# A change to a kernel

A Trainium2 kernel in raw Bass. Each change is traced through the code before it is run; then its result is given, and at the end why.

## The inputs

From the reference program:

~~~python
kernel_name = 'mk_xattn_ffn_d1_seqx_r8_5fa2e8'
~~~

The reference program's inputs, by name, type and shape:

~~~text
x: float32 [64, 64, 128]
ctx_1024: float32 [64, 64, 128]
L0_xattn_Wq: float32 [128, 128]
L0_xattn_bq: float32 [128]
L0_xattn_Wk: float32 [128, 128]
L0_xattn_bk: float32 [128]
L0_xattn_Wv: float32 [128, 128]
L0_xattn_bv: float32 [128]
L0_xattn_Wo: float32 [128, 128]
L0_xattn_bo: float32 [128]
L0_ffn_w1: float32 [512, 128]
L0_ffn_b1: float32 [512]
L0_ffn_w2: float32 [128, 512]
L0_ffn_b2: float32 [128]
~~~

## The kernel

This version passes the check below. Parts that the changes do not touch are left out, as marked.

~~~python
from contextlib import ExitStack
import concourse.bass as bass
from concourse import mybir
F32 = mybir.dt.float32
BF16 = mybir.dt.bfloat16
ALU = mybir.AluOpType
ACT = mybir.ActivationFunctionType
X = mybir.AxisListType.X
P = 128
HEADS, HD = 16, 8
SEQ = 64
PAIRS = HEADS // 2
HIDDEN = 512
MC = HIDDEN // P
CH = 512
BPC = CH // SEQ
TPC = CH // P
PARTS = 3
QB = SEQ // 32
MAGIC = 12582912.0
QP = 127.0
MIN_RANGE = 1e-6
EPS = 1e-5
SCALE = float(HD) ** -0.5
GROUP = 2
EARLY = {"ident": P, "wk": P, "wks": P, "wq": P, "wqs": P, "bk": 1, "bks": 1, "bq": 1, "bqs": 1,
         "cos": SEQ, "sin": SEQ, "wv": P}
LATE = {"wo": P, "bv": 1, "bo": P, "sel": P, "w1": HIDDEN, "b1": MC, "w2": HIDDEN, "b2": P}
# ... lines 29 to 34 left out
def build(nc, x, ctxT, early, late, out):
    tokens = x.shape[0]
    NCH = tokens // CH
    NT = tokens // P
    LOOPS = NCH // 2
    GPC = BPC // GROUP
    STEPS = 2 * GPC
    ROW = PAIRS * CH
    q_parts = nc.dram_tensor("q_parts", (NCH, 2, PARTS, HD, ROW), BF16, kind="Internal").ap()
    k_parts = nc.dram_tensor("k_parts", (NCH, 2, PARTS, HD, ROW), BF16, kind="Internal").ap()
    v_rows = nc.dram_tensor("v_rows", (tokens, P), F32, kind="Internal").ap()
    with ExitStack() as ctx:
        def sb(name, shape, dt=F32):
            return ctx.enter_context(nc.sbuf_tensor(name, shape, dt))
        def sem(name):
            return ctx.enter_context(nc.semaphore(name))
        def sem2(name):
            return [sem(f"{name}{u}") for u in range(2)]
        bank = [ctx.enter_context(nc.psum_tensor(f"bank{i}", [P, 512], F32)) for i in range(8)]
# ... lines 54 to 60 left out
        w_v, w_o, w1, w2, b1_sb, bv_sb = (param(n) for n in ("wv", "wo", "w1", "w2", "b1", "bv"))
        bo_bc, b2_bc, cos_sb, sin_sb, id_sb = (param(n) for n in ("bo", "b2", "cos", "sin", "ident"))
        sel_sb = param("sel")[0:2, :]
        w1q, w2q = sb("w1q", [P, HIDDEN], BF16), sb("w2q", [P, MC, P], BF16)
        b1s = sb("b1s", [P, MC])
        bv_bc, att_bias = sb("bv_bc", [P, P]), sb("att_bias", [P, P])
        id_bf, sel_bf = sb("id_bf", [P, P], BF16), sb("sel_bf", [2, P], BF16)
# ... lines 68 to 70 left out
        res = sb("res", [P, NT, P])
        xn2 = sb("xn2", [P, NT, P])
        stats = sb("stats", [P, 2 * TPC, 6])
        mv = sb("mv", [P, NT, 2])
        moments = sb("moments", [P, 2, 2])
        var2, rstd2 = sb("var2", [P, 2]), sb("rstd2", [P, 2])
        pool_gap, dve_gap = sb("pool_gap", [1, 1]), sb("dve_gap", [1, 1])
        eps_sb, zeros = sb("eps_sb", [P, 2]), sb("zeros", [GROUP * PAIRS * QB, 2, 32])
        var_eps, rstd = sb("var_eps", [P, NT]), sb("rstd", [P, NT])
        amax, amax1, amax_all = sb("amax", [P, NT]), sb("amax1", [P, 1]), sb("amax_all", [P, 1])
# ... lines 81 to 103 left out
        BLOCKS = GROUP * PAIRS * QB
        bmax = [sb(f"bmax{r}", [P, BLOCKS]) for r in range(2)]
        nmax = [sb(f"nmax{r}", [BLOCKS, 2, 32]) for r in range(2)]
        nmax_parts = [sb(f"nmax_parts{r}", [BLOCKS, 2, 2, 32], BF16) for r in range(2)]
        shift = [sb(f"shift{r}", [2, BLOCKS, 2, 32], BF16) for r in range(2)]
        probs = [sb(f"probs{r}", [P, GROUP, CH]) for r in range(2)]
        u_sb = [sb(f"u_sb{r}", [P, 2 * P]) for r in range(2)]
        rden = sb("rden", [P, PAIRS, 2])
        att = [sb(f"att{r}", [P, P]) for r in range(2)]
        attT = sb("attT", [P, P])
# ... lines 114 to 119 left out
        early_loaded, late_loaded = sem("early_loaded"), sem("late_loaded")
        x_loaded, c_loaded = sem2("x_loaded"), sem2("c_loaded")
        consts_ready, bias_psum, att_bias_ready = sem("consts_ready"), sem("bias_psum"), sem("att_bias_ready")
        bvbc_ready, k_zeroed, v_fixed = sem("bvbc_ready"), sem("k_zeroed"), sem("v_fixed")
# ... lines 124 to 127 left out
        xn_ready, xT_psum, xT_copied = sem("xn_ready"), sem("xT_psum"), sem("xT_copied")
        k_psum, q_psum, v_psum = sem("k_psum"), sem("q_psum"), sem("v_psum")
        v_copied, v_stored = sem("v_copied"), sem2("v_stored")
        roped_cos = [sem(f"roped_cos_{n}") for n in "kq"]
        roped_sin = [sem(f"roped_sin_{n}") for n in "kq"]
# ... lines 133 to 139 left out
        scores_done, bmax_done, bmaxT_done, nmax_done, nmax_hi, nmax_split = (
            sem("scores_done"), sem("bmax_done"), sem("bmaxT_done"), sem("nmax_done"),
            sem("nmax_hi"), sem("nmax_split"))
        shift_loaded = sem2("shift_loaded")
        shifted, exp_done, pv_done, u_copied, uT_done = (
            sem("shifted"), sem("exp_done"), sem("pv_done"), sem("u_copied"), sem("uT_done"))
        rden_ready, att_ready, attT_done, attT_copied, wo_done, bias_added, res_ready = (
            sem("rden_ready"), sem("att_ready"), sem("attT_done"), sem("attT_copied"),
            sem("wo_done"), sem("bias_added"), sem("res_ready"))
        raw_stats2, stats2_ready, eps2_added, rstd2_ready, xn2_ready = (
            sem("raw_stats2"), sem("stats2_ready"), sem("eps2_added"), sem("rstd2_ready"), sem("xn2_ready"))
        amax_ready, amax_bc, scale_step = sem("amax_ready"), sem("amax_bc"), sem("scale_step")
# ... lines 152 to 165 left out
        QK_LOADS = 8
        block = ctx.enter_context(nc.Block())
        LEAD_S, LEAD_MAX, LEAD_SHIFT, LEAD_PV, LEAD_TURN, LEAD_OUT, LEAD_NORM = 8, 7, 6, 5, 4, 3, 2
        def steps(eng, step):
            for t in range(-LEAD_S, 0):
                step(0, t, False)
            with eng.Fori(0, LOOPS - 1) as i:
                for t in range(STEPS):
                    step(i, t, False)
            for t in range(STEPS):
                step(LOOPS - 1, t, True)
        def chunks(eng, body, between=None):
            for u in range(2):
                body(0, u, False)
            with eng.Fori(1, LOOPS - 1) as i:
                for u in range(2):
                    body(i, u, False)
            if between is not None:
                between()
            for u in range(2):
                body(LOOPS - 1, u, True)
        def in_range(index, last):
            return index >= 0 and not (last and index >= STEPS)
        def value(eng, v):
            return v if isinstance(v, int) else eng.snap(v)
        def wait(eng, s, v):
            if not (isinstance(v, int) and v <= 0):
                eng.wait_ge(s, v)
        @block.sync
        def _(sp):
# ... lines 196 to 219 left out
            def load_qk(c, u, which):
                q, k = q_rows[u][:, :, :].rearrange("p j n -> p (j n)"), k_rows[u]
                loads = []
                for h in range(2):
                    row, more = h * 64, h * 64 + 2 * PARTS * HD
                    q_from = q_parts[c, h, :, :, :].rearrange("s d n -> (s d) n")
                    k_from = k_parts[c, h, :, :, :].rearrange("s d (j n) -> (s d) j n", j=PAIRS)
                    loads.append((q[row:more, :], q_from.unsqueeze(0).broadcast_to((2, PARTS * HD, ROW))))
                    loads.append((q[more:more + 16, :], q_from[0:16, :]))
                    loads.append((k[row:more, :, h, :], k_from[0:16, :, :].unsqueeze(0).broadcast_to((3, 16, PAIRS, CH))))
                    loads.append((k[more:more + 16, :, h, :], k_from[16:24, :, :].unsqueeze(0).broadcast_to((2, HD, PAIRS, CH))))
                for dst, src in loads[which * 4:which * 4 + 4]:
                    sp.dma_start(dst, src).then_inc(qk_loaded[u], 16)
            def load_v(batch, u):
                for h in range(2):
                    sp.dma_start(v_blk[u][h * 64:(h + 1) * 64, :, h, :],
                                 v_src[h, :, bass.ds(batch, BPC), :]).then_inc(v_loaded[u], 16)
            sp.wait_ge(v_psum, 1)
            sp.dma_start(cT[0], ctxT[:, 2 * CH:3 * CH]).then_inc(c_loaded[0], 16)
            for c in range(NCH):
                store(c)
                if c == 1:
                    sp.wait_ge(k_zeroed, 2)
                    sp.wait_ge(v_fixed, 4)
                if c in (1, 4):
                    u = c // 4
                    sp.wait_ge(parts_stored[0][u], 32)
                    sp.wait_ge(parts_stored[1][u], 32)
                    sp.wait_ge(v_stored[u], 16)
                if c in (1, 2, 4, 5):
                    load_qk(c // 4, c // 4, (c - 1) % 3)
                if c in (3, 6):
                    load_v((c // 3 - 1) * BPC, c // 3 - 1)
            def step(i, t, last):
                for which in range(2):
                    k = t + LEAD_SHIFT - 1 - which
                    if k >= 0 and k % GPC == GPC - 1 and not last:
                        chunk, count = value(sp, 2 * i + k // GPC + 2), value(sp, GROUP * (STEPS * i + k + 1))
                        sp.wait_ge(shifted, count)
                        load_qk(chunk, k // GPC % 2, which)
                k = t + LEAD_PV - 2
                if k >= 0 and k % GPC == GPC - 1 and not last:
                    batch, count = value(sp, (2 * i + k // GPC + 2) * BPC), value(sp, GROUP * (STEPS * i + k + 1))
                    sp.wait_ge(pv_done, count)
                    load_v(batch, k // GPC % 2)
                k = t + LEAD_MAX
                if in_range(k, last):
                    sp.wait_ge(nmax_split, STEPS * i + k + 1)
                    for h in range(2):
                        sp.dma_start(shift[k % 2][h:h + 1, :, :, :], nmax_parts[k % 2][:, h, :, :]).then_inc(shift_loaded[k % 2], 16)
            SP_FIRST = GPC - LEAD_SHIFT
            for t in range(-LEAD_S, SP_FIRST):
                step(0, t, False)
            for u in range(2):
                sp.wait_ge(v_stored[u], 16 * LOOPS)
# ... lines 275 to 287 left out
        def _(pe):
            pe.wait_ge(early_loaded, 16)
            def project(i, u, last):
                c = 2 * i + u
                pe.wait_ge(c_loaded[u], 16 * (i + 1))
                for m in range(2):
                    wait(pe, [roped_cos, roped_sin][m][0], c)
                    nc.tensor.matmul(bank[1 + m][:, :], w_qk[m], cT[u], start=True, stop=True).then_inc(k_psum, 1)
                pe.wait_ge(xn_ready, c + 1)
                wait(pe, xT_copied, c)
                for t in range(TPC):
                    mm = nc.tensor.transpose(bank[0][:, t * P:(t + 1) * P], xn[u][:, t, :], id_sb)
                mm.then_inc(xT_psum, 1)
                wait(pe, v_copied, c)
                for t in range(TPC):
                    mm = nc.tensor.matmul(bank[5][:, t * P:(t + 1) * P], cT[u][:, t * P:(t + 1) * P], w_v,
                                          start=True, stop=True)
                mm.then_inc(v_psum, 1)
                pe.wait_ge(xT_copied, c + 1)
                for m in range(2):
                    wait(pe, [roped_cos, roped_sin][m][1], c)
                    mm = nc.tensor.matmul(bank[3 + m][:, :], w_qk[2 + m], xT[u], start=True, stop=True)
                    mm.then_inc(q_psum, 1)
            def project_bias():
                pe.wait_ge(bvbc_ready, 1)
                nc.tensor.matmul(bank[7][:, 0:P], bv_bc[:, :], w_o, start=True, stop=True).then_inc(bias_psum, 1)
            chunks(pe, project, project_bias)
            pe.wait_ge(consts_ready, 1)
            for s in roped_cos + roped_sin + [xT_copied, v_copied]:
                pe.wait_ge(s, NCH)
            pe.wait_ge(att_bias_ready, 1)
            def weigh(i, k, e):
                u, b = k // GPC % 2, GROUP * (k % GPC) + e
                if b == 0:
                    pe.wait_ge(v_loaded[u], 32 * (i + k // STEPS + 1))
                pe.wait_ge(exp_done, GROUP * (STEPS * i + k) + e + 1)
                for j in range(PAIRS):
                    c, jj = j % 4, j // 4
                    mm = nc.tensor.matmul(bank[4][32 * c:32 * c + 32, jj * P + e * SEQ:jj * P + (e + 1) * SEQ],
                                          v_blk[u][:, b, :, :].rearrange("p x (d j) -> p (x d) j", j=PAIRS)[:, :, j],
                                          probs[k % 2][:, e, j * SEQ:(j + 1) * SEQ],
                                          start=True, stop=True, skip_group_check=True)
                mm.then_inc(pv_done, 1)
            def score(k, e, b0):
                u, b = k // GPC % 2, GROUP * (k % GPC) + e
                for j in range(PAIRS):
                    mm = nc.tensor.matmul(bank[b0 + e][:, j * SEQ:(j + 1) * SEQ],
                                          k_rows[u][:, j, :, :].rearrange("p h (k b) -> p (h k) b", b=BPC)[:, :, b],
                                          q_rows[u][:, j, b * SEQ:(b + 1) * SEQ],
                                          start=(j == 0), stop=True, skip_group_check=True)
                return mm
            def score_for_max(i, k, e):
                wait(pe, bmax_done, GROUP * (STEPS * i + k - 1) + e + 1)
                score(k, e, 0).then_inc(scores_done, 1)
            def step(i, t, last):
                k = t + LEAD_MAX
                if in_range(k, last):
                    g = STEPS * i + k
                    pe.wait_ge(bmax_done, GROUP * (g + 1))
                    wait(pe, nmax_hi, g)
                    nc.tensor.transpose(bank[5][0:BLOCKS, 0:P], bmax[k % 2][:, :], id_sb).then_inc(bmaxT_done, 1)
                k = t + LEAD_TURN
                if in_range(k, last):
                    g = STEPS * i + k
                    pe.wait_ge(u_copied, g + 1)
                    wait(pe, att_ready, g)
                    for jj in range(2):
                        mm = nc.tensor.transpose(bank[6][:, jj * P:(jj + 1) * P], u_sb[k % 2][:, jj * P:(jj + 1) * P], id_sb)
                    mm.then_inc(uT_done, 1)
                k = t + LEAD_OUT
                if in_range(k, last):
                    pe.wait_ge(attT_copied, STEPS * i + k + 1)
                    nc.tensor.matmul(bank[7][:, P:2 * P], attT[:, :], w_o, start=True, stop=True).then_inc(wo_done, 1)
                k = t + LEAD_PV
                if in_range(k, last):
                    weigh(i, k, 0)
                    weigh(i, k, 1)
                k = t + LEAD_S
                if in_range(k, last):
                    if k % GPC == 0:
                        pe.wait_ge(qk_loaded[k // GPC % 2], 16 * QK_LOADS * (i + k // STEPS + 1))
                    score_for_max(i, k, 0)
                    score_for_max(i, k, 1)
                k = t + LEAD_TURN
                if in_range(k, last):
                    g = STEPS * i + k
                    pe.wait_ge(att_ready, g + 1)
                    wait(pe, res_ready, g)
                    nc.tensor.transpose(bank[7][:, 0:P], att[k % 2][:, :], id_sb).then_inc(attT_done, 1)
                k = t + LEAD_SHIFT
                if in_range(k, last):
                    pe.wait_ge(shift_loaded[k % 2], 32 * (STEPS // 2 * i + k // 2 + 1))
                    for e in range(GROUP):
                        wait(pe, exp_done, GROUP * (STEPS * i + k - 1) + e + 1)
                        score(k, e, 2)
                        for part in range(2):
                            mm = nc.tensor.matmul(bank[2 + e][:, :], sel_bf[:, :],
                                                  shift[k % 2][:, e * PAIRS * QB:(e + 1) * PAIRS * QB, part, :],
                                                  start=False, stop=True, skip_group_check=True)
                        mm.then_inc(shifted, 1)
            steps(pe, step)
            pe.wait_ge(weights_quantized, 2)
            def up_turn(c, u, w):
                pe.wait_ge(xq_ready, c + 1)
                wait(pe, xqT_copied, w)
                for t in range(TPC):
                    mm = nc.tensor.transpose(bank[0][:, t * P // 2:(t + 1) * P // 2].bitcast(BF16),
                                             xq[u][:, t * P:(t + 1) * P], id_bf[:, :])
                mm.then_inc(xqT_psum, 1)
# ... lines 397 to 419 left out
        def _(act):
            def take_x(c, u):
                act.wait_ge(xT_psum, c + 1)
                wait(act, q_psum, 2 * c)
                nc.scalar.activation(xT[u], bank[0][:, :], ACT.Copy).then_inc(xT_copied, 1)
            def take_v(c, u, uses):
                act.wait_ge(v_psum, c + 1)
                wait(act, v_stored[u], 16 * uses)
                nc.scalar.activation(v_sb[u], bank[5][:, :].rearrange("p (t d) -> p t d", t=TPC), ACT.Copy).then_inc(v_copied, 1)
# ... lines 429 to 438 left out
                for n in range(2):
                    act.wait_ge(rest_ready[n], c + 1)
                    nc.scalar.activation(parts[n][u][:, 1, :], rest[n][u], ACT.Copy).then_inc(mid_ready[n], 1)
            take_x(0, 0)
            take_v(0, 0, 0)
            def to_bf16():
                act.wait_ge(late_loaded, 16)
                nc.scalar.activation(id_bf[:, :], id_sb, ACT.Copy)
                nc.scalar.activation(sel_bf[:, :], sel_sb, ACT.Copy).then_inc(consts_ready, 1)
            chunks(act, split, to_bf16)
            def step(i, t, last):
                k = t + LEAD_PV
                if in_range(k, last):
                    g = STEPS * i + k
                    act.wait_ge(pv_done, GROUP * (g + 1))
                    wait(act, uT_done, g - 1)
                    nc.scalar.activation(u_sb[k % 2][:, :], bank[4][:, 0:2 * P], ACT.Copy).then_inc(u_copied, 1)
                k = t + LEAD_TURN
                if in_range(k, last):
                    g = STEPS * i + k
                    act.wait_ge(attT_done, g + 1)
                    wait(act, wo_done, g)
                    nc.scalar.activation(attT[:, :], bank[7][:, 0:P], ACT.Copy).then_inc(attT_copied, 1)
                k = t + LEAD_SHIFT
                if in_range(k, last):
                    g = STEPS * i + k
                    for e in range(GROUP):
                        act.wait_ge(shifted, GROUP * g + e + 1)
                        wait(act, pv_done, GROUP * (g - 2) + e + 1)
                        nc.scalar.activation(probs[k % 2][:, e, :], bank[2 + e][:, :], ACT.Exp,
                                             scale=SCALE).then_inc(exp_done, 1)
            steps(act, step)
            def take_xqT(c, u):
                act.wait_ge(xqT_psum, c + 1)
                nc.scalar.activation(xqT[u][:, :], bank[0][:, 0:CH // 2].bitcast(BF16), ACT.Copy).then_inc(xqT_copied, 1)
# ... lines 474 to 490 left out
        def _(pool):
# ... lines 492 to 501 left out
            def rsqrt(c):
                tiles = slice(c * TPC, (c + 1) * TPC)
                pool.wait_ge(stats_ready, (c + 1) * TPC)
                nc.gpsimd.tensor_scalar(var_eps[:, tiles], mv[:, tiles, 1], EPS, None, ALU.add).then_inc(eps_added, 1)
                pool.wait_ge(eps_added, c + 1)
                nc.gpsimd.tensor_tensor(rstd[:, tiles], var_eps[:, tiles], neg_half[:, tiles], ALU.pow).then_inc(rstd_ready, 1)
            def split_rest(i, u, last):
                c = 2 * i + u
                for n in range(2):
                    pool.wait_ge(roped_cos[n], c + 1)
                    pool.wait_ge(roped_sin[n], c + 1)
                    wait(pool, lo_ready[n], c - 1)
                    nc.gpsimd.tensor_tensor(roped[n][u], by_cos[n][u], by_sin[n][u], ALU.add).then_inc(roped_ready[n], 1)
                for n in range(2):
                    pool.wait_ge(roped_ready[n], c + 1)
                    pool.wait_ge(hi_ready[n], c + 1)
                    nc.gpsimd.tensor_tensor(rest[n][u], roped[n][u], parts[n][u][:, 0, :],
                                            ALU.subtract).then_inc(rest_ready[n], 1)
                if isinstance(c, int) and c < 3:
                    for ahead in range(2 * c + 2, min(2 * c + 4, NCH)):
                        rsqrt(ahead)
# ... lines 523 to 527 left out
                rsqrt(ahead)
            pool.wait_ge(wmax_ready, 2)
            nc.gpsimd.partition_all_reduce(wmax_all[:, :], wmax[:, :], P, bass.bass_isa.ReduceOp.max).then_inc(wmax_bc, 1)
            with pool.Fori(1, LOOPS - 1) as i:
                for u in range(2):
                    split_rest(i, u, False)
            for u in range(2):
                split_rest(LOOPS - 1, u, True)
            pool.wait_ge(att_bias_ready, 1)
            def step(i, t, last):
                k = t + LEAD_MAX
                if in_range(k, last):
                    g, r = STEPS * i + k, k % 2
                    pool.wait_ge(nmax_done, g + 1)
                    m = nmax[r][:, :, :]
                    pool.wait_ge(nmax_hi, g + 1)
                    nc.gpsimd.tensor_tensor(nmax_parts[r][:, :, 1, :], m, nmax_parts[r][:, :, 0, :],
                                            ALU.subtract).then_inc(nmax_split, 1)
                k = t + LEAD_TURN
                if in_range(k, last):
                    tile = res[:, bass.ds(STEPS * i + k, 1), :].rearrange("p o d -> p (o d)")
                    nc.gpsimd.tensor_tensor(tile, tile, att_bias[:, :], ALU.add).then_inc(bias_added, 1)
                k = t + LEAD_OUT
                if in_range(k, last):
                    g, r = STEPS * i + k, k % 2
                    pool.wait_ge(stats2_ready, g + 1)
                    nc.gpsimd.tensor_tensor(var2[:, r:r + 1], moments[:, r, 1:2], eps_sb[:, 0:1], ALU.add).then_inc(eps2_added, 1)
                    pool.wait_ge(eps2_added, g + 1)
                    nc.gpsimd.tensor_tensor(rstd2[:, r:r + 1], var2[:, r:r + 1], neg_half[:, 0:1], ALU.pow).then_inc(rstd2_ready, 1)
            steps(pool, step)
            pool.wait_ge(amax_ready, 1)
            nc.gpsimd.partition_all_reduce(amax_all[:, :], amax1[:, :], P, bass.bass_isa.ReduceOp.max).then_inc(amax_bc, 1)
            pool.wait_ge(hmax_ready, 1)
# ... lines 561 to 567 left out
        def _(dve):
# ... lines 569 to 593 left out
            def tile_of(buf, g):
                return buf[:, bass.ds(g, 1), :].rearrange("p o d -> p (o d)")
# ... lines 596 to 614 left out
            def chunk(i, u, last):
                c = 2 * i + u
                if not last:
                    xnorm(c + 2, u)
                if not last or u == 0:
                    for n in range(2):
                        rope(c + 1, 1 - u, n, False)
                for n in range(2):
                    lows(c, u, n)
# ... lines 624 to 628 left out
            nc.vector.tensor_reduce(wmax[:, 0:1], w1, X, ALU.max, apply_absolute_value=True).then_inc(wmax_ready, 1)
            nc.vector.tensor_reduce(wmax[:, 1:2], w2, X, ALU.max, apply_absolute_value=True).then_inc(wmax_ready, 1)
            chunk(0, 1, False)
            dve.wait_ge(rstd_ready, NCH)
            with dve.Fori(1, LOOPS - 1) as i:
                for u in range(2):
                    chunk(i, u, False)
            dve.wait_ge(bias_psum, 1)
            nc.vector.tensor_tensor(att_bias[:, :], bank[7][:, 0:P], bo_bc, ALU.add).then_inc(att_bias_ready, 1)
            dve.wait_ge(wmax_bc, 1)
            nc.vector.tensor_scalar(wscale[:, :], wmax_all[:, :], MIN_RANGE, 1.0 / QP, ALU.max, ALU.mult).then_inc(wq_step, 1)
            dve.wait_ge(wq_step, 1)
            nc.vector.reciprocal(winv[:, :], wscale[:, :]).then_inc(wq_step, 1)
            dve.wait_ge(wq_step, 2)
            nc.vector.tensor_scalar(w1, w1, winv[:, 0:1], MAGIC, ALU.mult, ALU.add).then_inc(wq_step, 1)
            nc.vector.tensor_scalar(w2, w2, winv[:, 1:2], MAGIC, ALU.mult, ALU.add).then_inc(wq_step, 1)
            dve.wait_ge(wq_step, 4)
            nc.vector.tensor_scalar(w1q[:, :], w1, -MAGIC, None, ALU.add).then_inc(weights_quantized, 1)
            nc.vector.tensor_scalar(w2q[:, :, :].rearrange("p m n -> p (m n)"), w2, -MAGIC, None,
                                    ALU.add).then_inc(weights_quantized, 1)
            for u in range(2):
                chunk(LOOPS - 1, u, True)
            def block_max(i, k, e):
                g, r = STEPS * i + k, k % 2
                dve.wait_ge(scores_done, GROUP * g + e + 1)
                wait(dve, bmaxT_done, g - 1)
                nc.vector.tensor_reduce(bmax[r][:, e * PAIRS * QB:(e + 1) * PAIRS * QB],
                                        bank[e][:, :].rearrange("p (a q) -> p a q", q=32),
                                        X, ALU.max, apply_transpose=True).then_inc(bmax_done, 1)
            def step(i, t, last):
                k = t + LEAD_MAX
                if in_range(k, last):
                    g = STEPS * i + k
                    dve.wait_ge(bmaxT_done, g + 1)
                    wait(dve, nmax_split, g - 1)
                    nc.vector.tensor_reduce(nmax[k % 2][:, :, :],
                                            bank[5][0:BLOCKS, 0:P].rearrange("p (h k q) -> p h q k", h=2, k=2),
                                            X, ALU.max, negate=True).then_inc(nmax_done, 1)
                    wait(dve, shift_loaded[k % 2], 32 * (STEPS // 2 * i + k // 2))
                    nc.vector.tensor_reduce(nmax_parts[k % 2][:, :, 0, :],
                                            bank[5][0:BLOCKS, 0:P].rearrange("p (h k q) -> p h q k", h=2, k=2),
                                            X, ALU.max, negate=True).then_inc(nmax_hi, 1)
                k = t + LEAD_TURN
                if in_range(k, last):
                    g = STEPS * i + k
                    dve.wait_ge(uT_done, g + 1)
                    turned = bank[6][:, 0:2 * P].rearrange("p (j x d) -> p j x d", x=4, d=HD)
                    nc.vector.reciprocal(rden[:, :, :], turned[:, :, 2:4, 0]).then_inc(rden_ready, 1)
                    dve.wait_ge(rden_ready, g + 1)
                    wait(dve, attT_done, g - 1)
                    nc.vector.tensor_tensor(
                        att[k % 2][:, :].rearrange("p (j h d) -> p j h d", h=2, d=HD), turned[:, :, 0:2, :],
                        rden[:, :, :].unsqueeze(3).broadcast_to((P, PAIRS, 2, HD)), ALU.mult).then_inc(att_ready, 1)
                k = t + LEAD_OUT
                if in_range(k, last):
                    g = STEPS * i + k
                    dve.wait_ge(wo_done, g + 1)
                    dve.wait_ge(bias_added, g + 1)
                    nc.vector.tensor_tensor(tile_of(res, g), bank[7][:, P:2 * P], tile_of(res, g), ALU.add).then_inc(res_ready, 1)
                k = t + LEAD_OUT
                if in_range(k, last):
                    dve.wait_ge(res_ready, STEPS * i + k + 1)
                k = t + LEAD_NORM
                if in_range(k, last):
                    g, r = STEPS * i + k, k % 2
                    dve.wait_ge(rstd2_ready, g + 1)
                    nc.vector.tensor_scalar(tile_of(xn2, g), tile_of(res, g), moments[:, r, 0:1], rstd2[:, r:r + 1],
                                            ALU.subtract, ALU.mult).then_inc(xn2_ready, 1)
                k = t + LEAD_S
                if in_range(k, last):
                    block_max(i, k, 0)
                    block_max(i, k, 1)
                k = t + LEAD_OUT
                if in_range(k, last):
                    g, r = STEPS * i + k, k % 2
                    nc.vector.bn_stats(stats[:, r, :], tile_of(res, g)).then_inc(raw_stats2, 1)
                    dve.wait_ge(raw_stats2, g + 1)
                    nc.vector.memset(dve_gap[:, :], 0.0)
                    nc.vector.bn_aggr(moments[:, r, :], stats[:, r, :]).then_inc(stats2_ready, 1)
                k = t + LEAD_NORM
                if in_range(k, last):
                    g = STEPS * i + k
                    dve.wait_ge(xn2_ready, g + 1)
                    nc.vector.tensor_reduce(amax[:, bass.ds(g, 1)], tile_of(xn2, g), X, ALU.max,
                                            apply_absolute_value=True).then_inc(scale_step, 1)
            steps(dve, step)
            dve.wait_ge(scale_step, NT)
            nc.vector.tensor_reduce(amax1[:, :], amax[:, :], X, ALU.max).then_inc(amax_ready, 1)
            dve.wait_ge(amax_bc, 1)
# ... lines 718 to 766 left out
def kernel(**inputs):
# ... lines 768 to 770 left out
    def arr(name):
        return np.asarray(inputs[name])
    def swapped(a):
        return np.ascontiguousarray(a.reshape(HEADS, 2, HD // 2, *a.shape[1:])[:, ::-1].reshape(a.shape))
# ... lines 775 to 785 left out
    def table(a):
        return by_half(np.tile(a, (HEADS, 1)).astype(np.float32))
# ... lines 788 to 808 left out
    for name, a in data.items():
        a = np.ascontiguousarray(a)
        arrays[f"in_{name}"] = a
        args.append(nc.dram_tensor(f"in_{name}", a.shape, mybir.dt.from_np(a.dtype), kind="ExternalInput").ap())
    args.append(nc.dram_tensor("out_0", arrays["in_x"].shape, F32, kind="ExternalOutput").ap())
# ... lines 814 to 817 left out
~~~

## The check

Each version is built for the chip and then run in the instruction-level simulator with its race detector on. The run must end, and the outputs must be finite and agree with the reference within bounds. A version can fail by a data race, a semaphore race, a deadlock, NaN or inf, wrong values, a read of memory that it has not written, or a refusal by the build. The simulator fills memory that was never written with NaN and refuses most reads of bytes that still belong to an earlier tile. The race detector takes semaphore waits and drains, with what follows from them, as order. Queue order serves between TensorE's matmuls and transposes, except in the row-tile case below; on another engine it does not order a compute instruction's write after an earlier compute instruction's read, whatever the distance. It also counts as data races, when nothing orders them, two engines on one PSUM bank and 32-partition quadrant, reads included; two matmuls from different row tiles of one tiling mode into one bank and quadrant; and two Pool instructions in which different Q7 cores both read or both write the same 16 partitions, the cores being counted from each operand's start partition. A wait on an engine's compute instruction covers its earlier compute instructions. Most reads of SBUF or PSUM bytes last written under another tensor's name are refused, padding included.

## Change 1, to the kernel above

~~~diff
--- before.py
+++ after.py
@@ -166,22 +166,21 @@
         QK_LOADS = 8
         block = ctx.enter_context(nc.Block())
         LEAD_S, LEAD_MAX, LEAD_SHIFT, LEAD_PV, LEAD_TURN, LEAD_OUT, LEAD_NORM = 8, 7, 6, 5, 4, 3, 2
+        EARLY_STEPS = 2
         def steps(eng, step):
-            for t in range(-LEAD_S, 0):
+            for t in range(EARLY_STEPS - LEAD_S, 0):
                 step(0, t, False)
             with eng.Fori(0, LOOPS - 1) as i:
                 for t in range(STEPS):
                     step(i, t, False)
             for t in range(STEPS):
                 step(LOOPS - 1, t, True)
-        def chunks(eng, body, between=None):
+        def chunks(eng, body):
             for u in range(2):
                 body(0, u, False)
             with eng.Fori(1, LOOPS - 1) as i:
                 for u in range(2):
                     body(i, u, False)
-            if between is not None:
-                between()
             for u in range(2):
                 body(LOOPS - 1, u, True)
         def in_range(index, last):
@@ -234,9 +233,28 @@
                 for h in range(2):
                     sp.dma_start(v_blk[u][h * 64:(h + 1) * 64, :, h, :],
                                  v_src[h, :, bass.ds(batch, BPC), :]).then_inc(v_loaded[u], 16)
+            def step(i, t, last):
+                for which in range(2):
+                    k = t + LEAD_SHIFT - 1 - which
+                    if k >= 0 and k % GPC == GPC - 1 and not last:
+                        chunk, count = value(sp, 2 * i + k // GPC + 2), value(sp, GROUP * (STEPS * i + k + 1))
+                        sp.wait_ge(shifted, count)
+                        load_qk(chunk, k // GPC % 2, which)
+                k = t + LEAD_PV - 2
+                if k >= 0 and k % GPC == GPC - 1 and not last:
+                    batch, count = value(sp, (2 * i + k // GPC + 2) * BPC), value(sp, GROUP * (STEPS * i + k + 1))
+                    sp.wait_ge(pv_done, count)
+                    load_v(batch, k // GPC % 2)
+                k = t + LEAD_MAX
+                if in_range(k, last):
+                    sp.wait_ge(nmax_split, STEPS * i + k + 1)
+                    for h in range(2):
+                        sp.dma_start(shift[k % 2][h:h + 1, :, :, :], nmax_parts[k % 2][:, h, :, :]).then_inc(shift_loaded[k % 2], 16)
             sp.wait_ge(v_psum, 1)
             sp.dma_start(cT[0], ctxT[:, 2 * CH:3 * CH]).then_inc(c_loaded[0], 16)
             for c in range(NCH):
+                if c >= NCH - EARLY_STEPS:
+                    step(0, c - NCH + EARLY_STEPS - LEAD_S, False)
                 store(c)
                 if c == 1:
                     sp.wait_ge(k_zeroed, 2)
@@ -250,25 +268,8 @@
                     load_qk(c // 4, c // 4, (c - 1) % 3)
                 if c in (3, 6):
                     load_v((c // 3 - 1) * BPC, c // 3 - 1)
-            def step(i, t, last):
-                for which in range(2):
-                    k = t + LEAD_SHIFT - 1 - which
-                    if k >= 0 and k % GPC == GPC - 1 and not last:
-                        chunk, count = value(sp, 2 * i + k // GPC + 2), value(sp, GROUP * (STEPS * i + k + 1))
-                        sp.wait_ge(shifted, count)
-                        load_qk(chunk, k // GPC % 2, which)
-                k = t + LEAD_PV - 2
-                if k >= 0 and k % GPC == GPC - 1 and not last:
-                    batch, count = value(sp, (2 * i + k // GPC + 2) * BPC), value(sp, GROUP * (STEPS * i + k + 1))
-                    sp.wait_ge(pv_done, count)
-                    load_v(batch, k // GPC % 2)
-                k = t + LEAD_MAX
-                if in_range(k, last):
-                    sp.wait_ge(nmax_split, STEPS * i + k + 1)
-                    for h in range(2):
-                        sp.dma_start(shift[k % 2][h:h + 1, :, :, :], nmax_parts[k % 2][:, h, :, :]).then_inc(shift_loaded[k % 2], 16)
             SP_FIRST = GPC - LEAD_SHIFT
-            for t in range(-LEAD_S, SP_FIRST):
+            for t in range(EARLY_STEPS - LEAD_S, SP_FIRST):
                 step(0, t, False)
             for u in range(2):
                 sp.wait_ge(v_stored[u], 16 * LOOPS)
@@ -308,14 +309,6 @@
                     wait(pe, [roped_cos, roped_sin][m][1], c)
                     mm = nc.tensor.matmul(bank[3 + m][:, :], w_qk[2 + m], xT[u], start=True, stop=True)
                     mm.then_inc(q_psum, 1)
-            def project_bias():
-                pe.wait_ge(bvbc_ready, 1)
-                nc.tensor.matmul(bank[7][:, 0:P], bv_bc[:, :], w_o, start=True, stop=True).then_inc(bias_psum, 1)
-            chunks(pe, project, project_bias)
-            pe.wait_ge(consts_ready, 1)
-            for s in roped_cos + roped_sin + [xT_copied, v_copied]:
-                pe.wait_ge(s, NCH)
-            pe.wait_ge(att_bias_ready, 1)
             def weigh(i, k, e):
                 u, b = k // GPC % 2, GROUP * (k % GPC) + e
                 if b == 0:
@@ -323,7 +316,7 @@
                 pe.wait_ge(exp_done, GROUP * (STEPS * i + k) + e + 1)
                 for j in range(PAIRS):
                     c, jj = j % 4, j // 4
-                    mm = nc.tensor.matmul(bank[4][32 * c:32 * c + 32, jj * P + e * SEQ:jj * P + (e + 1) * SEQ],
+                    mm = nc.tensor.matmul(bank[0][32 * c:32 * c + 32, jj * P + e * SEQ:jj * P + (e + 1) * SEQ],
                                           v_blk[u][:, b, :, :].rearrange("p x (d j) -> p (x d) j", j=PAIRS)[:, :, j],
                                           probs[k % 2][:, e, j * SEQ:(j + 1) * SEQ],
                                           start=True, stop=True, skip_group_check=True)
@@ -338,26 +331,27 @@
                 return mm
             def score_for_max(i, k, e):
                 wait(pe, bmax_done, GROUP * (STEPS * i + k - 1) + e + 1)
-                score(k, e, 0).then_inc(scores_done, 1)
+                if e == 0:
+                    wait(pe, nmax_hi, STEPS * i + k)
+                score(k, e, 6).then_inc(scores_done, 1)
             def step(i, t, last):
                 k = t + LEAD_MAX
                 if in_range(k, last):
                     g = STEPS * i + k
                     pe.wait_ge(bmax_done, GROUP * (g + 1))
-                    wait(pe, nmax_hi, g)
-                    nc.tensor.transpose(bank[5][0:BLOCKS, 0:P], bmax[k % 2][:, :], id_sb).then_inc(bmaxT_done, 1)
+                    nc.tensor.transpose(bank[6][0:BLOCKS, 0:P], bmax[k % 2][:, :], id_sb).then_inc(bmaxT_done, 1)
                 k = t + LEAD_TURN
                 if in_range(k, last):
                     g = STEPS * i + k
                     pe.wait_ge(u_copied, g + 1)
                     wait(pe, att_ready, g)
                     for jj in range(2):
-                        mm = nc.tensor.transpose(bank[6][:, jj * P:(jj + 1) * P], u_sb[k % 2][:, jj * P:(jj + 1) * P], id_sb)
+                        mm = nc.tensor.transpose(bank[5][:, jj * P:(jj + 1) * P], u_sb[k % 2][:, jj * P:(jj + 1) * P], id_sb)
                     mm.then_inc(uT_done, 1)
                 k = t + LEAD_OUT
                 if in_range(k, last):
                     pe.wait_ge(attT_copied, STEPS * i + k + 1)
-                    nc.tensor.matmul(bank[7][:, P:2 * P], attT[:, :], w_o, start=True, stop=True).then_inc(wo_done, 1)
+                    nc.tensor.matmul(bank[3][:, P:2 * P], attT[:, :], w_o, start=True, stop=True).then_inc(wo_done, 1)
                 k = t + LEAD_PV
                 if in_range(k, last):
                     weigh(i, k, 0)
@@ -373,18 +367,32 @@
                     g = STEPS * i + k
                     pe.wait_ge(att_ready, g + 1)
                     wait(pe, res_ready, g)
-                    nc.tensor.transpose(bank[7][:, 0:P], att[k % 2][:, :], id_sb).then_inc(attT_done, 1)
+                    nc.tensor.transpose(bank[3][:, 0:P], att[k % 2][:, :], id_sb).then_inc(attT_done, 1)
                 k = t + LEAD_SHIFT
                 if in_range(k, last):
                     pe.wait_ge(shift_loaded[k % 2], 32 * (STEPS // 2 * i + k // 2 + 1))
                     for e in range(GROUP):
                         wait(pe, exp_done, GROUP * (STEPS * i + k - 1) + e + 1)
-                        score(k, e, 2)
+                        score(k, e, 1)
                         for part in range(2):
-                            mm = nc.tensor.matmul(bank[2 + e][:, :], sel_bf[:, :],
+                            mm = nc.tensor.matmul(bank[1 + e][:, :], sel_bf[:, :],
                                                   shift[k % 2][:, e * PAIRS * QB:(e + 1) * PAIRS * QB, part, :],
                                                   start=False, stop=True, skip_group_check=True)
                         mm.then_inc(shifted, 1)
+            for u in range(2):
+                project(0, u, False)
+            pe.wait_ge(bvbc_ready, 1)
+            nc.tensor.matmul(bank[7][:, 0:P], bv_bc[:, :], w_o, start=True, stop=True).then_inc(bias_psum, 1)
+            with pe.Fori(1, LOOPS - 1) as i:
+                for u in range(2):
+                    project(i, u, False)
+            pe.wait_ge(att_bias_ready, 1)
+            for u in range(2):
+                project(LOOPS - 1, u, True)
+                step(0, u - LEAD_S, False)
+            pe.wait_ge(consts_ready, 1)
+            for s in roped_cos + roped_sin + [xT_copied, v_copied]:
+                pe.wait_ge(s, NCH)
             steps(pe, step)
             pe.wait_ge(weights_quantized, 2)
             def up_turn(c, u, w):
@@ -439,33 +447,33 @@
                 for n in range(2):
                     act.wait_ge(rest_ready[n], c + 1)
                     nc.scalar.activation(parts[n][u][:, 1, :], rest[n][u], ACT.Copy).then_inc(mid_ready[n], 1)
+                if isinstance(c, int) and c == 1:
+                    act.wait_ge(late_loaded, 16)
+                    nc.scalar.activation(id_bf[:, :], id_sb, ACT.Copy)
+                    nc.scalar.activation(sel_bf[:, :], sel_sb, ACT.Copy).then_inc(consts_ready, 1)
             take_x(0, 0)
             take_v(0, 0, 0)
-            def to_bf16():
-                act.wait_ge(late_loaded, 16)
-                nc.scalar.activation(id_bf[:, :], id_sb, ACT.Copy)
-                nc.scalar.activation(sel_bf[:, :], sel_sb, ACT.Copy).then_inc(consts_ready, 1)
-            chunks(act, split, to_bf16)
+            chunks(act, split)
             def step(i, t, last):
                 k = t + LEAD_PV
                 if in_range(k, last):
                     g = STEPS * i + k
                     act.wait_ge(pv_done, GROUP * (g + 1))
                     wait(act, uT_done, g - 1)
-                    nc.scalar.activation(u_sb[k % 2][:, :], bank[4][:, 0:2 * P], ACT.Copy).then_inc(u_copied, 1)
+                    nc.scalar.activation(u_sb[k % 2][:, :], bank[0][:, 0:2 * P], ACT.Copy).then_inc(u_copied, 1)
                 k = t + LEAD_TURN
                 if in_range(k, last):
                     g = STEPS * i + k
                     act.wait_ge(attT_done, g + 1)
                     wait(act, wo_done, g)
-                    nc.scalar.activation(attT[:, :], bank[7][:, 0:P], ACT.Copy).then_inc(attT_copied, 1)
+                    nc.scalar.activation(attT[:, :], bank[3][:, 0:P], ACT.Copy).then_inc(attT_copied, 1)
                 k = t + LEAD_SHIFT
                 if in_range(k, last):
                     g = STEPS * i + k
                     for e in range(GROUP):
                         act.wait_ge(shifted, GROUP * g + e + 1)
                         wait(act, pv_done, GROUP * (g - 2) + e + 1)
-                        nc.scalar.activation(probs[k % 2][:, e, :], bank[2 + e][:, :], ACT.Exp,
+                        nc.scalar.activation(probs[k % 2][:, e, :], bank[1 + e][:, :], ACT.Exp,
                                              scale=SCALE).then_inc(exp_done, 1)
             steps(act, step)
             def take_xqT(c, u):
@@ -512,6 +520,8 @@
                     pool.wait_ge(roped_sin[n], c + 1)
                     wait(pool, lo_ready[n], c - 1)
                     nc.gpsimd.tensor_tensor(roped[n][u], by_cos[n][u], by_sin[n][u], ALU.add).then_inc(roped_ready[n], 1)
+                if last and u == 1:
+                    step(0, 1 - LEAD_S, False)
                 for n in range(2):
                     pool.wait_ge(roped_ready[n], c + 1)
                     pool.wait_ge(hi_ready[n], c + 1)
@@ -528,12 +538,6 @@
                 rsqrt(ahead)
             pool.wait_ge(wmax_ready, 2)
             nc.gpsimd.partition_all_reduce(wmax_all[:, :], wmax[:, :], P, bass.bass_isa.ReduceOp.max).then_inc(wmax_bc, 1)
-            with pool.Fori(1, LOOPS - 1) as i:
-                for u in range(2):
-                    split_rest(i, u, False)
-            for u in range(2):
-                split_rest(LOOPS - 1, u, True)
-            pool.wait_ge(att_bias_ready, 1)
             def step(i, t, last):
                 k = t + LEAD_MAX
                 if in_range(k, last):
@@ -554,6 +558,12 @@
                     nc.gpsimd.tensor_tensor(var2[:, r:r + 1], moments[:, r, 1:2], eps_sb[:, 0:1], ALU.add).then_inc(eps2_added, 1)
                     pool.wait_ge(eps2_added, g + 1)
                     nc.gpsimd.tensor_tensor(rstd2[:, r:r + 1], var2[:, r:r + 1], neg_half[:, 0:1], ALU.pow).then_inc(rstd2_ready, 1)
+            with pool.Fori(1, LOOPS - 1) as i:
+                for u in range(2):
+                    split_rest(i, u, False)
+            for u in range(2):
+                split_rest(LOOPS - 1, u, True)
+            pool.wait_ge(att_bias_ready, 1)
             steps(pool, step)
             pool.wait_ge(amax_ready, 1)
             nc.gpsimd.partition_all_reduce(amax_all[:, :], amax1[:, :], P, bass.bass_isa.ReduceOp.max).then_inc(amax_bc, 1)
@@ -629,12 +639,75 @@
             nc.vector.tensor_reduce(wmax[:, 0:1], w1, X, ALU.max, apply_absolute_value=True).then_inc(wmax_ready, 1)
             nc.vector.tensor_reduce(wmax[:, 1:2], w2, X, ALU.max, apply_absolute_value=True).then_inc(wmax_ready, 1)
             chunk(0, 1, False)
+            dve.wait_ge(bias_psum, 1)
+            nc.vector.tensor_tensor(att_bias[:, :], bank[7][:, 0:P], bo_bc, ALU.add).then_inc(att_bias_ready, 1)
             dve.wait_ge(rstd_ready, NCH)
+            def block_max(i, k, e):
+                g, r = STEPS * i + k, k % 2
+                dve.wait_ge(scores_done, GROUP * g + e + 1)
+                wait(dve, bmaxT_done, g - 1)
+                nc.vector.tensor_reduce(bmax[r][:, e * PAIRS * QB:(e + 1) * PAIRS * QB],
+                                        bank[6 + e][:, :].rearrange("p (a q) -> p a q", q=32),
+                                        X, ALU.max, apply_transpose=True).then_inc(bmax_done, 1)
+            def step(i, t, last):
+                k = t + LEAD_MAX
+                if in_range(k, last):
+                    g = STEPS * i + k
+                    dve.wait_ge(bmaxT_done, g + 1)
+                    wait(dve, nmax_split, g - 1)
+                    nc.vector.tensor_reduce(nmax[k % 2][:, :, :],
+                                            bank[6][0:BLOCKS, 0:P].rearrange("p (h k q) -> p h q k", h=2, k=2),
+                                            X, ALU.max, negate=True).then_inc(nmax_done, 1)
+                    wait(dve, shift_loaded[k % 2], 32 * (STEPS // 2 * i + k // 2))
+                    nc.vector.tensor_reduce(nmax_parts[k % 2][:, :, 0, :],
+                                            bank[6][0:BLOCKS, 0:P].rearrange("p (h k q) -> p h q k", h=2, k=2),
+                                            X, ALU.max, negate=True).then_inc(nmax_hi, 1)
+                k = t + LEAD_TURN
+                if in_range(k, last):
+                    g = STEPS * i + k
+                    dve.wait_ge(uT_done, g + 1)
+                    turned = bank[5][:, 0:2 * P].rearrange("p (j x d) -> p j x d", x=4, d=HD)
+                    nc.vector.reciprocal(rden[:, :, :], turned[:, :, 2:4, 0]).then_inc(rden_ready, 1)
+                    dve.wait_ge(rden_ready, g + 1)
+                    wait(dve, attT_done, g - 1)
+                    nc.vector.tensor_tensor(
+                        att[k % 2][:, :].rearrange("p (j h d) -> p j h d", h=2, d=HD), turned[:, :, 0:2, :],
+                        rden[:, :, :].unsqueeze(3).broadcast_to((P, PAIRS, 2, HD)), ALU.mult).then_inc(att_ready, 1)
+                k = t + LEAD_OUT
+                if in_range(k, last):
+                    g = STEPS * i + k
+                    dve.wait_ge(wo_done, g + 1)
+                    dve.wait_ge(bias_added, g + 1)
+                    nc.vector.tensor_tensor(tile_of(res, g), bank[3][:, P:2 * P], tile_of(res, g), ALU.add).then_inc(res_ready, 1)
+                k = t + LEAD_OUT
+                if in_range(k, last):
+                    dve.wait_ge(res_ready, STEPS * i + k + 1)
+                k = t + LEAD_NORM
+                if in_range(k, last):
+                    g, r = STEPS * i + k, k % 2
+                    dve.wait_ge(rstd2_ready, g + 1)
+                    nc.vector.tensor_scalar(tile_of(xn2, g), tile_of(res, g), moments[:, r, 0:1], rstd2[:, r:r + 1],
+                                            ALU.subtract, ALU.mult).then_inc(xn2_ready, 1)
+                k = t + LEAD_S
+                if in_range(k, last):
+                    block_max(i, k, 0)
+                    block_max(i, k, 1)
+                k = t + LEAD_OUT
+                if in_range(k, last):
+                    g, r = STEPS * i + k, k % 2
+                    nc.vector.bn_stats(stats[:, r, :], tile_of(res, g)).then_inc(raw_stats2, 1)
+                    dve.wait_ge(raw_stats2, g + 1)
+                    nc.vector.memset(dve_gap[:, :], 0.0)
+                    nc.vector.bn_aggr(moments[:, r, :], stats[:, r, :]).then_inc(stats2_ready, 1)
+                k = t + LEAD_NORM
+                if in_range(k, last):
+                    g = STEPS * i + k
+                    dve.wait_ge(xn2_ready, g + 1)
+                    nc.vector.tensor_reduce(amax[:, bass.ds(g, 1)], tile_of(xn2, g), X, ALU.max,
+                                            apply_absolute_value=True).then_inc(scale_step, 1)
             with dve.Fori(1, LOOPS - 1) as i:
                 for u in range(2):
                     chunk(i, u, False)
-            dve.wait_ge(bias_psum, 1)
-            nc.vector.tensor_tensor(att_bias[:, :], bank[7][:, 0:P], bo_bc, ALU.add).then_inc(att_bias_ready, 1)
             dve.wait_ge(wmax_bc, 1)
             nc.vector.tensor_scalar(wscale[:, :], wmax_all[:, :], MIN_RANGE, 1.0 / QP, ALU.max, ALU.mult).then_inc(wq_step, 1)
             dve.wait_ge(wq_step, 1)
@@ -646,71 +719,10 @@
             nc.vector.tensor_scalar(w1q[:, :], w1, -MAGIC, None, ALU.add).then_inc(weights_quantized, 1)
             nc.vector.tensor_scalar(w2q[:, :, :].rearrange("p m n -> p (m n)"), w2, -MAGIC, None,
                                     ALU.add).then_inc(weights_quantized, 1)
-            for u in range(2):
-                chunk(LOOPS - 1, u, True)
-            def block_max(i, k, e):
-                g, r = STEPS * i + k, k % 2
-                dve.wait_ge(scores_done, GROUP * g + e + 1)
-                wait(dve, bmaxT_done, g - 1)
-                nc.vector.tensor_reduce(bmax[r][:, e * PAIRS * QB:(e + 1) * PAIRS * QB],
-                                        bank[e][:, :].rearrange("p (a q) -> p a q", q=32),
-                                        X, ALU.max, apply_transpose=True).then_inc(bmax_done, 1)
-            def step(i, t, last):
-                k = t + LEAD_MAX
-                if in_range(k, last):
-                    g = STEPS * i + k
-                    dve.wait_ge(bmaxT_done, g + 1)
-                    wait(dve, nmax_split, g - 1)
-                    nc.vector.tensor_reduce(nmax[k % 2][:, :, :],
-                                            bank[5][0:BLOCKS, 0:P].rearrange("p (h k q) -> p h q k", h=2, k=2),
-                                            X, ALU.max, negate=True).then_inc(nmax_done, 1)
-                    wait(dve, shift_loaded[k % 2], 32 * (STEPS // 2 * i + k // 2))
-                    nc.vector.tensor_reduce(nmax_parts[k % 2][:, :, 0, :],
-                                            bank[5][0:BLOCKS, 0:P].rearrange("p (h k q) -> p h q k", h=2, k=2),
-                                            X, ALU.max, negate=True).then_inc(nmax_hi, 1)
-                k = t + LEAD_TURN
-                if in_range(k, last):
-                    g = STEPS * i + k
-                    dve.wait_ge(uT_done, g + 1)
-                    turned = bank[6][:, 0:2 * P].rearrange("p (j x d) -> p j x d", x=4, d=HD)
-                    nc.vector.reciprocal(rden[:, :, :], turned[:, :, 2:4, 0]).then_inc(rden_ready, 1)
-                    dve.wait_ge(rden_ready, g + 1)
-                    wait(dve, attT_done, g - 1)
-                    nc.vector.tensor_tensor(
-                        att[k % 2][:, :].rearrange("p (j h d) -> p j h d", h=2, d=HD), turned[:, :, 0:2, :],
-                        rden[:, :, :].unsqueeze(3).broadcast_to((P, PAIRS, 2, HD)), ALU.mult).then_inc(att_ready, 1)
-                k = t + LEAD_OUT
-                if in_range(k, last):
-                    g = STEPS * i + k
-                    dve.wait_ge(wo_done, g + 1)
-                    dve.wait_ge(bias_added, g + 1)
-                    nc.vector.tensor_tensor(tile_of(res, g), bank[7][:, P:2 * P], tile_of(res, g), ALU.add).then_inc(res_ready, 1)
-                k = t + LEAD_OUT
-                if in_range(k, last):
-                    dve.wait_ge(res_ready, STEPS * i + k + 1)
-                k = t + LEAD_NORM
-                if in_range(k, last):
-                    g, r = STEPS * i + k, k % 2
-                    dve.wait_ge(rstd2_ready, g + 1)
-                    nc.vector.tensor_scalar(tile_of(xn2, g), tile_of(res, g), moments[:, r, 0:1], rstd2[:, r:r + 1],
-                                            ALU.subtract, ALU.mult).then_inc(xn2_ready, 1)
-                k = t + LEAD_S
-                if in_range(k, last):
-                    block_max(i, k, 0)
-                    block_max(i, k, 1)
-                k = t + LEAD_OUT
-                if in_range(k, last):
-                    g, r = STEPS * i + k, k % 2
-                    nc.vector.bn_stats(stats[:, r, :], tile_of(res, g)).then_inc(raw_stats2, 1)
-                    dve.wait_ge(raw_stats2, g + 1)
-                    nc.vector.memset(dve_gap[:, :], 0.0)
-                    nc.vector.bn_aggr(moments[:, r, :], stats[:, r, :]).then_inc(stats2_ready, 1)
-                k = t + LEAD_NORM
-                if in_range(k, last):
-                    g = STEPS * i + k
-                    dve.wait_ge(xn2_ready, g + 1)
-                    nc.vector.tensor_reduce(amax[:, bass.ds(g, 1)], tile_of(xn2, g), X, ALU.max,
-                                            apply_absolute_value=True).then_inc(scale_step, 1)
+            chunk(LOOPS - 1, 0, True)
+            step(0, -LEAD_S, False)
+            step(0, 1 - LEAD_S, False)
+            chunk(LOOPS - 1, 1, True)
             steps(dve, step)
             dve.wait_ge(scale_step, NT)
             nc.vector.tensor_reduce(amax1[:, :], amax[:, :], X, ALU.max).then_inc(amax_ready, 1)
~~~

### Trace

1. The hunks, in order.
 - `EARLY_STEPS = 2`; `steps` starts at t = -6; `chunks` loses `between`.
 - SP: `step` moves above the store loop and runs at c = NCH-2 and NCH-1 (t = -8, -7) before `store(c)`; its own loop starts at -6.
 - PE: weigh goes from bank 4 to 0, max scores from 0/1 to 6/7, bmaxT from 5 to 6, uT from 6 to 5, attT and wo from 7 to 3, shift scores from 2/3 to 1/2. The `nmax_hi` wait moves from the transpose to `score_for_max` e = 0. The bias matmul comes after chunk 1. Steps -8 and -7 follow the last two projections.
 - ACT: the bf16 constants go into `split` at c == 1; the read banks change.
 - Pool: step -7 sits inside the last `split_rest`.
 - DVE: the att_bias add comes after `chunk(0, 1)`; steps -8 and -7 run between the last two chunks; the banks change.

2. Constants: BPC = 8, GPC = 4, STEPS = 8, BLOCKS = 32. The SP loads at c = 6 suggest NCH of at least 7; NCH = 8, LOOPS = 4 serve for the runs below.

3. Is every removed step still run once? t = -8: PE and DVE have k = 0 under LEAD_S; Pool, ACT and SP have no index at or above 0. t = -7: LEAD_MAX k = 0 and LEAD_S k = 1. SP runs it at c = 7, PE after project 7, DVE before its last chunk, Pool inside `split_rest(3, 1, True)`. ACT has SHIFT k = -1 there, nothing. All five then begin at -6, so no step is doubled or lost.

4. Does the early bias close a cycle? PE runs projects 0 and 1, then `pe.wait_ge(bvbc_ready, 1)`. DVE's `chunk(0, 1)` ropes chunk 2, which needs project 2, after that wait. The producer of `bvbc_ready` is in left-out lines. No printed line after `chunk(0, 1)` on DVE, nor after Pool's line 527, makes it, so an omitted earlier line must. On Pool, `split_rest` of chunks 0 and 1 needs ropes 0 and 1, both before DVE's `chunk(0, 1)`. `dve.wait_ge(rstd_ready, NCH)` follows that chunk in both versions. No printed line shows a cycle. DVE then waits `bias_psum`, whose matmul needs nothing from later chunks.

5. Bank 7: the bias matmul writes it, DVE reads it into `att_bias`, and score e = 1 overwrites it at step -8. PE's `pe.wait_ge(att_bias_ready, 1)` precedes both final projects and that step, so the read is over.

6. ACT at c == 1 waits `late_loaded`. Can that starve? DVE reads w1, a late parameter, before `chunk(0, 1)`, so the load cannot rest on anything after that chunk. At this point ACT has already issued its `mid_ready` increments for chunk 1. In the runtime loop c is not an int, and the last ints are 6 and 7, so the block is emitted once. PE waits `consts_ready` before the first use of `sel_bf`, at t = -6.

7. The early run, engine by engine.
 - PE: project 6; step -8 waits `qk_loaded[0]` at 128. SP issued those eight loads at c = 1 and 2. Scores go to banks 6 and 7 (`bmax_done` targets -1 and 0, `nmax_hi` 0, all skipped). scores_done = 2.
 - PE project 7 needs roped counts of 7, from DVE chunk 5, and xT copies from ACT, neither behind a new step.
 - DVE chunk 6 ropes chunk 7 after project 7, runs lows 6, then block_max gives bmax_done = 2.
 - PE step -7 waits bmax_done 2 and transposes; bmaxT_done = 1. It then waits nmax_hi 1 before score k = 1.
 - DVE step -7 waits bmaxT_done 1, writes nmax and the high part (shift_loaded target 0), nmax_hi = 1, then waits scores_done 3 and 4. PE supplies them.
 - Pool has added roped 7 (DVE's ropes precede its steps), waits nmax_done 1 and nmax_hi 1, splits, then continues to `rest`.
 - SP at c = 7 waits nmax_split 1, sends two DMAs, then `store(7)`. The body of `store` is left out; none of the printed producers above waits on chunk 7 having been stored. DVE's last chunk follows and is fed by Pool and ACT.
 The order is acyclic.

8. Bank 6 now holds both scores and bmaxT. Does one overwrite the other too soon? For step g the transpose waits `bmax_done` 2(g+1), so both score reads are done. DVE reads bank 6 twice, ending in `nmax_hi` g+1. The next e = 0 score, k = g+1, has `wait(pe, nmax_hi, STEPS * i + k)`, exactly g+1. Middle trip i = 1, t = 0: transpose g = 15, DVE makes nmax_hi 16, score 8+8 = 16 waits 16. Last lap: LEAD_S indices past 7 are skipped; the last transpose still waits its bmax. The transpose covers partitions 0 to 31; its next overwriter is the waited score.

9. Does that stricter wait hang PE in the steady loop? DVE's nmax at t needs `nmax_split` g-1 and the shift DMA of k-2, from Pool and SP two steps back. SP there waits on `shifted` and `pv_done` of still earlier PE steps. DVE's earlier step needs uT, attT of two indices back, wo and scores, all issued by PE before step t. Pool's `stats2_ready` comes from DVE in that older step. Nothing waits on PE work behind the new wait.

10. Accumulation: score uses start only at j = 0, clearing the bank; the other columns overwrite. In banks 1 and 2 the sel matmuls add after that score. The Trainium skill's page on PSUM makes a start clear bits across the bank per quadrant; the next start in bank 6 is after all bmaxT reads, and nothing later adds onto it.

11. The projection banks: bank 0 (xT, read by ACT), 1 to 4 (roped by DVE), 5 (v, read by ACT). First new uses are at t = -6 or later. PE waits all four roped semaphores, `xT_copied` and `v_copied` at NCH before `steps`. Step -7 touches only 6 and 7.

12. Bank 0 recurrence: weigh k = t+5 follows the TURN wait `u_copied` for k = t+4. Bank 5: `att_ready` g protects uT. Bank 3: wo waits `attT_copied`; the next attT waits `res_ready` g, so both DVE and ACT have left it. Each move is applied on writer and reader: u_sb reads 0, `turned` 5, attT and res 3, exp 1+e, block_max 6+e, nmax 6.

13. Early SBUF accesses: q_rows and k_rows were already loaded during projection; bmax, nmax, nmax_parts and shift have their own `sb` tensors. Pool's subtraction keeps partitions 0 to 31 and its own Q7 cores. The tail begins with `xq_ready`, after all norm work, whose chain passes through exp, PV and att. Its remaining banks are in left-out lines.

14. The riskiest access is the shared bank 6: closed by `bmax_done` before the transpose and the new `nmax_hi` before the next score. The second risk, bank 7 under the bias, closes with `att_bias_ready`. No printed fault remains; left-out producers leave slight doubt. The forecast is a pass.

Verdict before the run: it passes the check (chance of passing: 88 in 100).

### Result

The version passed the check.

## Why change 1 passed

A near version deadlocked:

~~~text
DeadlockException: Deadlock detected!
simulate(): machine quiescent with 6 timeline(s) still parked — deadlock:
  Core 0: PE waits for DVE, DVE waits for PE.
  The program has branches, so an instruction said to be still to come may never run.
  Core 0: PE is stuck at I-478 (EventSemaphore, just before kernel.py:329): att_bias_ready (Sem108) is 0 and must be >= 1. DVE I-3346 (TensorTensor, kernel.py:708) would add 1, but comes 13 instructions after I-3326, where DVE is stuck.
[cut]
~~~

From that version to this one (the hunks that bear on the fault; 5 others are left out):

~~~diff
--- before.py
+++ after.py
@@ -183,6 +183,4 @@
                     body(i, u, False)
             for u in range(2):
-                if before is not None:
-                    before(u)
                 body(LOOPS - 1, u, True)
         def in_range(index, last):
@@ -382,11 +380,15 @@
                                                   start=False, stop=True, skip_group_check=True)
                         mm.then_inc(shifted, 1)
-            def before(u):
-                if u == 0:
-                    pe.wait_ge(bvbc_ready, 1)
-                    nc.tensor.matmul(bank[7][:, 0:P], bv_bc[:, :], w_o, start=True, stop=True).then_inc(bias_psum, 1)
-                    pe.wait_ge(att_bias_ready, 1)
+            for u in range(2):
+                project(0, u, False)
+            pe.wait_ge(bvbc_ready, 1)
+            nc.tensor.matmul(bank[7][:, 0:P], bv_bc[:, :], w_o, start=True, stop=True).then_inc(bias_psum, 1)
+            with pe.Fori(1, LOOPS - 1) as i:
+                for u in range(2):
+                    project(i, u, False)
+            pe.wait_ge(att_bias_ready, 1)
+            for u in range(2):
+                project(LOOPS - 1, u, True)
                 step(0, u - LEAD_S, False)
-            chunks(pe, project, before)
             pe.wait_ge(consts_ready, 1)
             for s in roped_cos + roped_sin + [xT_copied, v_copied]:
@@ -638,4 +640,6 @@
             nc.vector.tensor_reduce(wmax[:, 1:2], w2, X, ALU.max, apply_absolute_value=True).then_inc(wmax_ready, 1)
             chunk(0, 1, False)
+            dve.wait_ge(bias_psum, 1)
+            nc.vector.tensor_tensor(att_bias[:, :], bank[7][:, 0:P], bo_bc, ALU.add).then_inc(att_bias_ready, 1)
             dve.wait_ge(rstd_ready, NCH)
             def block_max(i, k, e):
@@ -705,6 +709,4 @@
                 for u in range(2):
                     chunk(i, u, False)
-            dve.wait_ge(bias_psum, 1)
-            nc.vector.tensor_tensor(att_bias[:, :], bank[7][:, 0:P], bo_bc, ALU.add).then_inc(att_bias_ready, 1)
             dve.wait_ge(wmax_bc, 1)
             nc.vector.tensor_scalar(wscale[:, :], wmax_all[:, :], MIN_RANGE, 1.0 / QP, ALU.max, ALU.mult).then_inc(wq_step, 1)
~~~

PE stops at `pe.wait_ge(att_bias_ready, 1)` before the last two projections, because step -8 overwrites bank 7, which still holds the bias product until DVE has read it. This is where the change could most easily deadlock: DVE must reach its `att_bias` add without any projection that lies behind that wait.

Here the add follows `chunk(0, 1, False)`. That chunk ropes chunk 2, so it needs project 2. PE issues project 2 in the loop `pe.Fori(1, LOOPS - 1)`, ahead of the wait. The bias matmul comes after project 1, so `bias_psum` also arrives in time.

In the near version the add stood after DVE's chunk loop. The loop's last trip ropes `c + 1`, the first of the last two chunks, whose projection PE issues only after `att_bias_ready`. The message shows that cycle: PE at `att_bias_ready` 0, and DVE I-3346, the add, 13 instructions after I-3326, where DVE is stuck. That I-3326 is the rope's wait is likely; `rope` is not printed.

The deciding rule comes from the code: in-order queues whose waits must not form a cycle.

The shared bank 6 is held by `wait(pe, nmax_hi, STEPS * i + k)`; no run of a version without it is shown.

On a chip. No chip run of this version is shown, and a pass in the simulator leaves that open.

The trace in hindsight. Step 4 decided it: the bias matmul follows project 1, and `chunk(0, 1)`, by the printed calls, needs no projection later than project 2, so the add needs nothing that PE issues after its `att_bias_ready` wait. Step 5 closed bank 7 with the same wait, and step 8 closed bank 6 with the `nmax_hi` count of 16 against 16. Step 2's eight chunks were a guess from the printed loads. Steps 4, 7 and 13 rested on left-out lines: the producer of `bvbc_ready`, the body of `store`, and the tail's banks. The pass settles that none of these deadlocks or races in the simulator.

To carry over. When an early start of one phase makes an engine wait inside an earlier phase's loop, list everything the signalling engine must finish before its increment, and check that none of it needs work the waiting engine issues after that wait.
